# A change to a kernel

A Trainium2 kernel in raw Bass. Each change is traced through the code before it is run; then its result is given, and at the end why.

## The inputs

From the reference program:

~~~python
kernel_name = 'mk_cond_seq_d4_seqx_r2_28f49e'
~~~

The reference program's inputs, by name, type and shape:

~~~text
x: float32 [8, 512, 512]
cond_2048: float32 [8, 1024]
cond_1024: float32 [8, 512]
mask_BxS_ik0: int32 [8, 512]
mask_BxSx1_fk1: float32 [8, 512, 1]
mask_BxS_ff1: float32 [8, 512]
L0_cond_norm_scale: float32 [512]
L0_cond_norm_bias: float32 [512]
L0_cond_Wq: float32 [512, 512]
L0_cond_bq: float32 [512]
L0_cond_Wk: float32 [512, 512]
L0_cond_bk: float32 [512]
L0_cond_Wv: float32 [512, 512]
L0_cond_bv: float32 [512]
L0_cond_film_emb_W: float32 [1024, 1024]
L0_cond_film_emb_b: float32 [1024]
L0_cond_film_norm_scale: float32 [512]
L0_cond_film_norm_bias: float32 [512]
L0_cond_film_out_W: float32 [512, 512]
L0_cond_film_out_b: float32 [512]
L1_cond_ln_w: float32 [512]
L1_cond_ln_b: float32 [512]
L1_cond_Wq: float32 [512, 512]
L1_cond_bq: float32 [512]
L1_cond_Wk: float32 [512, 512]
L1_cond_bk: float32 [512]
L1_cond_Wv: float32 [512, 512]
L1_cond_bv: float32 [512]
L1_cond_W_emb: float32 [1024, 1024]
L1_cond_b_emb: float32 [1024]
L1_cond_ln2_w: float32 [512]
L1_cond_ln2_b: float32 [512]
L1_cond_W_out: float32 [512, 512]
L1_cond_b_out: float32 [512]
L2_cond_norm_w: float32 [512]
L2_cond_norm_b: float32 [512]
L2_cond_q_w: float32 [512, 512]
L2_cond_q_b: float32 [512]
L2_cond_k_w: float32 [512, 512]
L2_cond_k_b: float32 [512]
L2_cond_v_w: float32 [512, 512]
L2_cond_v_b: float32 [512]
L2_cond_emb_w: float32 [1024, 1024]
L2_cond_emb_b: float32 [1024]
L2_cond_sb_norm_w: float32 [512]
L2_cond_sb_norm_b: float32 [512]
L2_cond_out_w: float32 [512, 512]
L2_cond_out_b: float32 [512]
L3_cond_norm1_g: float32 [512]
L3_cond_norm1_b: float32 [512]
L3_cond_norm2_g: float32 [512]
L3_cond_norm2_b: float32 [512]
L3_cond_Wx: float32 [1024, 512]
L3_cond_bx: float32 [1024]
L3_cond_Wz: float32 [1024, 512]
L3_cond_bz: float32 [1024]
L3_cond_Wf: float32 [512, 1024]
L3_cond_bf: float32 [512]
L3_cond_Wada: float32 [1536, 1024]
L3_cond_bada: float32 [1536]
L3_cond_Wc1: float32 [1024, 1024]
L3_cond_bc1: float32 [1024]
L3_cond_Wc2: float32 [1024, 1024]
L3_cond_bc2: float32 [1024]
L3_cond_Wdbc1: float32 [96, 1024]
L3_cond_Wdt1: float32 [1024, 64]
L3_cond_bdt1: float32 [1024]
L3_cond_Alog1: float32 [1024, 16]
L3_cond_Dp1: float32 [1024]
L3_cond_Wdbc2: float32 [96, 1024]
L3_cond_Wdt2: float32 [1024, 64]
L3_cond_bdt2: float32 [1024]
L3_cond_Alog2: float32 [1024, 16]
L3_cond_Dp2: float32 [1024]
~~~

## The kernel

This version passes the check below. Parts that the changes do not touch are left out, as marked.

~~~python
import concourse.bass as bass
from concourse import mybir
from contextlib import ExitStack
F32 = mybir.dt.float32
I32 = mybir.dt.int32
ALU = mybir.AluOpType
ACT = mybir.ActivationFunctionType
AX = mybir.AxisListType
P = 128
B = 8
T = 512
D = 512
E = 1024
N = 16
R = 64
TT = T // P
DT = D // P
ET = E // P
EPS = 1e-5
NEG = -1.0e30
SP_CAP = 40.0
NW, NB, BQ, BK, FS, FH, N2W, N2B = range(8)
# ... lines 23 to 29 stand in the diff
        for engine in set(self.by):
            self.per[engine] = self.by.count(engine)
        self.n = len(self.by)
    def full(self, b, name, k=0):
        return (b + 1) * self.n + self.first[name] + k + 1
    def drained(self, b, name, k=0):
        at = self.first[name] + k
        engine = self.by[at]
        return engine, (b + 1) * self.per[engine] + self.by[: at + 1].count(engine)
    def before(self, b, name, k, ring):
        at = self.first[name] + k - ring
        if at >= 0:
            engine = self.by[at]
# ... lines 43 to 48 stand in the diff
    def take(self, name):
        self.held.append(self.nc.alloc_semaphore(name=name))
# ... lines 51 to 55 left out
def prologue(nc, sems, d, mod_all, banks):
    with ExitStack() as ctx:
        sb = lambda n, s, t=F32: ctx.enter_context(nc.sbuf_tensor("pro_" + n, s, t))
# ... lines 59 to 73 left out
        full, drained, mod_step, ada_ready = sem("full"), sem("drained"), sem("mod_step"), sem("ada_ready")
# ... lines 75 to 77 left out
        with nc.Block() as block:
# ... lines 79 to 151 left out
            def _(dve):
# ... lines 153 to 187 left out
                for s in range(2):
                    for m in range(8):
# ... lines 190 to 193 left out
                        dve.tensor_copy(fused[i % 2][:, :], banks[3 + i % 2][:, :]).then_inc(fused_ready, 1)
                dve.wait_ge(fused_full, 18)
                dve.tensor_tensor(mod_all["bzc"][:, :], banks[5][:, 0:16], mod_all["ssm_cols"][:, BC:BC + 16], ALU.add)
def attention_layer(nc, sems, d, mod_all, banks, layer, x_in, x_out):
    H = (16, 8, 16)[layer]
# ... lines 199 to 209 stand in the diff
    HG = 4
    NG = H // HG
    UNITS = TT * H
    with ExitStack() as ctx:
        sb = lambda n, s, t=F32: ctx.enter_context(nc.sbuf_tensor(pre + n, s, t))
# ... lines 215 to 217 left out
        rows = sb("rows", [P, 3, D])
# ... lines 219 to 221 left out
        keep_in = sb("keep_in", [P, B * TT], I32 if layer == 0 else F32)
        keep = sb("keep", [P, B * TT])
# ... lines 224 to 235 stand in the diff
        y_stats = sb("y_stats", [P, TT, 6])
        y_mv = sb("y_mv", [P, TT, 2])
        y_rstd = sb("y_rstd", [P, TT])
        k_max = sb("k_max", [P, DT])
        k_sum = sb("k_sum", [P, DT])
        q_max = sb("q_max", [P, TT, H])
        q_sum = sb("q_sum", [P, TT, H])
# ... lines 243 to 253 stand in the diff
        x_loaded = [sem(f"x_loaded{j}") for j in range(2)]
        mask_loaded = [sem(f"mask_loaded{j}") for j in range(2)]
        x_stored = [sem(f"x_stored{j}") for j in range(2)]
        psum_full = sem("psum_full")
        drained = {"act": sem("act_drained"), "dve": sem("dve_drained")}
        mask_ready, stats_ready, mv_ready = sem("mask_ready"), sem("stats_ready"), sem("mv_ready")
        var_ready, rstd_ready, xn_ready, xb_ready = sem("var_ready"), sem("rstd_ready"), sem("xn_ready"), sem("xb_ready")
        k_max_ready, k_exp_ready, rk_ready = sem("k_max_ready"), sem("k_exp_ready"), sem("rk_ready")
        k_norm_ready = sem("k_norm_ready")
        q_max_ready, q_sub_ready, q_exp_ready = sem("q_max_ready"), sem("q_sub_ready"), sem("q_exp_ready")
        q_sum_ready, v_ready, out_ready = sem("q_sum_ready"), sem("v_ready"), sem("out_ready")
# ... lines 265 to 267 left out
        pt_full, pt_ready, pv_done, y_drained = sem("pt_full"), sem("pt_ready"), sem("pv_done"), sem("y_drained")
        def wait_bank(pe, b, name, k):
# ... lines 270 to 288 stand in the diff
        def transposes(pe, b, name, src):
            for k in range(4):
                wait_bank(pe, b, name, k)
                for i in range(4):
                    last = pe.transpose(bank_of(name, k)[:, i * P:(i + 1) * P], src[:, i, k * P:(k + 1) * P],
                                        ident[:, :])
                last.then_inc(psum_full, 1)
        def project_t(pe, b, name, weight):
            for m in range(DT):
                wait_bank(pe, b, name, m)
                for k in range(DT):
                    last = pe.matmul(bank_of(name, m)[:, :], weight[:, k, m * P:(m + 1) * P], xn_t[:, k, :],
                                     start=(k == 0), stop=(k == DT - 1))
                last.then_inc(psum_full, 1)
        def project(pe, b, name, src_t, weight):
            for t in range(TT):
                wait_bank(pe, b, name, t)
                for k in range(DT):
                    last = pe.matmul(bank_of(name, t)[:, :], src_t[:, k, t * P:(t + 1) * P], weight[:, k, :],
                                     start=(k == 0), stop=(k == DT - 1))
                last.then_inc(psum_full, 1)
        def attention_pe(pe, b):
            pe.wait_ge(*wait_drained(b, "Q", DT - 1))
            def scores(g):
                quad, t = g // TT, g % TT
                for i in range(HG):
                    if g > 0:
                        pe.wait_ge(s_drained, b * UNITS + g * HG + i - HG + 1)
                    head = slice(dh * i, dh * (i + 1))
# ... lines 318 to 399 left out
        with nc.Block() as block:
            @block.sync
            def _(sp):
# ... lines 403 to 408 left out
                sp.dma_start(rows[:, :, :].rearrange("p r n -> p (r n)"),
                             d["att_rows"][layer:layer + 1, :].broadcast_to([P, 3 * D])).then_inc(w_loaded, 16)
                sp.dma_start(ident[:, :], d["ident"]).then_inc(w_loaded, 16)
                sp.dma_start(block_mask[:, :], d["block_masks"][:, 1 if dh == 64 else 0, :]).then_inc(w_loaded, 16)
                sp.dma_start(keep_in[:, :], d[f"mask{layer}_t"]).then_inc(w_loaded, 16)
                def load(b, j):
# ... lines 415 to 449 stand in the diff
            def _(pool):
# ... lines 451 to 521 stand in the diff
                            wait_bank(pe, b, "A", g)
# ... lines 523 to 553 stand in the diff
                    dve.tensor_scalar(keep[:, :], keep_in[:, :], 1.0, None, ALU.not_equal).then_inc(const_ready, 1)
# ... lines 555 to 557 left out
                col = lambda v, k: cols[:, v * DT + k:v * DT + k + 1]
                def norm_stats(b, src, out, agg, stats_sem, agg_sem):
                    for t in range(TT):
                        dve.bn_stats(out[:, t, :], src[:, t, :]).then_inc(stats_sem, 1)
                    for t in range(TT):
# ... lines 563 to 569 stand in the diff
                                          ).then_inc(mask_ready, 1)
# ... lines 571 to 603 stand in the diff
                        dve.wait_ge(rk_ready, b + 1)
# ... lines 605 to 608 left out
                    for t in range(TT):
                        dve.wait_ge(psum_full, st.full(b, "V", t))
                        dve.tensor_tensor(v_tm[:, t, :], bank_of("V", t)[:, :], rows[:, 1, :], ALU.add
                                          ).then_inc(drained["dve"], 1)
                        dve.wait_ge(*wait_drained(b, "V", t))
                        dve.tensor_scalar(v_tm[:, t, :], v_tm[:, t, :], keep[:, bass.ds(b * TT + t, 1)], None, ALU.mult
                                          ).then_inc(v_ready, 1)
# ... lines 616 to 623 stand in the diff
                            dve.wait_ge(psum_full, st.full(b, "A", g))
                            if layer == 0:
                                ins = dve.tensor_tensor(attn[:, g, :], bank_of("A", g)[:, 0:P], block_mask[:, :],
                                                        ALU.mult)
                            else:
                                ins = dve.scalar_tensor_tensor(attn[:, g, :], bank_of("A", g)[:, 0:P],
                                                               k_sum[:, g:g + 1], block_mask[:, :], ALU.mult, ALU.mult)
                            ins.then_inc(drained["dve"], 1)
                        dve.wait_ge(q_sum_ready, 2 * b + 2)
                        for t in range(TT):
                            dve.wait_ge(psum_full, st.full(b, "Y", t))
                            dve.tensor_tensor(y[:, t, :].rearrange("p (h e) -> p h e", e=dh),
                                              bank_of("Y", t)[:, :].rearrange("p (h e) -> p h e", e=dh),
                                              q_sum[:, t, :].unsqueeze(2).broadcast_to([P, H, dh]), ALU.mult
# ... lines 638 to 656 stand in the diff
    plan = []
    for p in range(PARTS):
        plan += [(f"Z1{p}", 2, "act"), (f"O{p}", 1, "dve")]
# ... lines 660 to 662 left out
    st = Stages(plan)
    RING = 2
    def bank_of(name, k):
        return banks[6 if name[:2] == "Z1" else 7 if name[0] == "O" else 6 + (st.first[name] + k) % RING]
    GE = 4
    UNITS = 4
    STEPS = UNITS * N
# ... lines 670 to 673 left out
    with ExitStack() as ctx:
        sb = lambda n, s, t=F32: ctx.enter_context(nc.sbuf_tensor("ssm_" + n, s, t))
# ... lines 676 to 689 left out
        skip, xs, xn = work[:, 0], work[:, 1], work[:, 2]
        x = sb("x", [P, TT, D])
        xn_t = sb("xn_t", [P, DT, T])
# ... lines 693 to 709 left out
        w_loaded, const_ready, passed = sem("w_loaded"), sem("const_ready"), sem("passed")
        half_ready, w_out_loaded = sem("half_ready"), sem("w_out_loaded")
        x_loaded, x_stored, ada_loaded, gate_loaded = sem("x_loaded"), sem("x_stored"), sem("ada_loaded"), sem("gate_loaded")
        resid_stored, resid_loaded = sem("resid_stored"), sem("resid_loaded")
        ring_loaded = [sem(f"ring_loaded{i}") for i in range(2)]
        full = sem("full")
        drained = {"act": sem("act_drained"), "dve": sem("dve_drained")}
        stats_ready, mv_ready, var_ready, rstd_ready = sem("stats_ready"), sem("mv_ready"), sem("var_ready"), sem("rstd_ready")
        stats2_ready, mv2_ready, var2_ready, rstd2_ready = sem("stats2_ready"), sem("mv2_ready"), sem("var2_ready"), sem("rstd2_ready")
        xn_ready, xs_ready, xn2_ready, resid_ready = sem("xn_ready"), sem("xs_ready"), sem("xn2_ready"), sem("resid_ready")
# ... lines 720 to 724 left out
        silu_ready, gated, out_ready = sem("silu_ready"), sem("gated"), sem("out_ready")
        def wait_drained(b, name, k):
            engine, count = st.drained(b, name, k)
            return drained[engine], count
        def ring_count(b, name, i):
            return (b * 12 + (BUILT[name] * 4 + 4) + i + 1) * 16
        def batches(eng, before, body, after):
            before()
            body(0, True, False)
            with eng.Fori(1, B - 1) as b:
# ... lines 735 to 755 stand in the diff
                sp.dma_start(ident[:, :], d["ident"]).then_inc(w_loaded, 16)
# ... lines 757 to 759 left out
                sp.dma_start(bf_row[:, :], d["bf_row"].broadcast_to([P, D])).then_inc(w_loaded, 16)
# ... lines 761 to 836 left out
                def norms(b):
                    rsqrt(b, mv, rstd, mv_ready, var_ready, rstd_ready)
                    rsqrt(b, mv2, rstd2, mv2_ready, var2_ready, rstd2_ready)
                    rows = lambda row: row.unsqueeze(1).broadcast_to([P, TT, D])
                    pool.tensor_tensor(skip, xs, rows(bf_row[:, :]), ALU.add).then_inc(resid_ready, 1)
                    pool.wait_ge(resid_ready, b * 3 + 1)
                    pool.tensor_tensor(skip, skip, rows(ada[:, 2, :]), ALU.mult).then_inc(resid_ready, 1)
                    pool.wait_ge(resid_ready, b * 3 + 2)
                    pool.wait_ge(xn_ready, (b + 1) * TT)
                    pool.tensor_tensor(x[:, :, :], skip, x[:, :, :], ALU.add).then_inc(resid_ready, 1)
# ... lines 847 to 864 left out
                def body(b, first, last):
                    pool.wait_ge(resid_ready, (b + 1) * 3)
                    pool.wait_ge(full, st.full(b - 1, "T", DT - 1))
                    direction(b, 0)
                    if not last:
                        pool.wait_ge(x_loaded, (b + 2) * 16)
                        norms(b + 1)
                        pool.wait_ge(resid_ready, (b + 2) * 3)
                        pool.wait_ge(full, st.full(b, "T", DT - 1))
                    direction(b, 1)
# ... lines 875 to 878 left out
            def _(act):
# ... lines 880 to 885 left out
                def drain(b, name, k, out, func, bank=None, **kw):
                    act.wait_ge(full, st.full(b, name, k))
                    act.activation(out, bank_of(name, k if bank is None else bank)[:, :], func, **kw
                                   ).then_inc(drained["act"], 1)
# ... lines 890 to 898 left out
                    out = tile({"Z0": z[0], "Z1": z[1], "MX": mx}[name])
# ... lines 900 to 908 left out
                def norms(b):
                    for k in range(DT):
                        drain(b, "T", k, xn_t[:, k, :], ACT.Identity, scale=cols[:, G2 + k:G2 + k + 1],
                              bias=cols[:, B2 + k:B2 + k + 1])
# ... lines 913 to 946 left out
                def deltas(b, sums):
                    sums()
                    if not isinstance(b, int) or b >= 0:
                        act.wait_ge(gated, (b + 1) * ET)
                    act.wait_ge(*wait_drained(b, "Z0", ET - 1))
                    softplus((b + 1) * 2, direct=True)
                def before():
                    for j in range(2):
                        load_ring("Z0", j, j)
                    around_front(act, drained["act"], "act", lambda: norms(-1),
                                 lambda: [drain_tile(-1, "Z0", m, m % 2, "Z1") for m in range(ET)], deltas)
                def body(b, first, last):
                    act.wait_ge(dbu_ready, SPARE + b * STEPS)
                    unit(b, 0, 0, "Z1", "MX")
                    act.wait_ge(full, st.full(b, "Y00", 0))
                    unit(b, 0, 1, "MX", None if last else "Z0")
                    act.wait_ge(*wait_drained(b, "MX", ET - 1))
                    for m in range(ET):
# ... lines 965 to 977 stand in the diff
                        deltas(b, lambda: None)
                act.preload_act_table_set("natural_log_exp_and_others")
                batches(act, before, body, lambda: None)
            @block.tensor
            def _(pe):
                pe.sem_inc(turned, 1)
# ... lines 984 to 993 left out
                def norms(b):
                    pe.wait_ge(xn2_ready, (b + 2) * TT)
                    for k in range(DT):
                        wait_bank(b, "T", k)
                        for t in range(TT):
                            last = pe.transpose(bank_of("T", k)[:, t * P:(t + 1) * P], xn[:, t, k * P:(k + 1) * P], ident[:, :])
                        last.then_inc(full, 1)
# ... lines 1001 to 1024 left out
                def unit(b, s, g, name, first=False):
# ... lines 1026 to 1041 left out
                    if name == "Z1":
                        pe.wait_ge(*wait_drained(b - 1, "DL0", ET - 1))
                        for p in range(PARTS):
                            for j in range(2):
                                if 2 * p + j > 0:
                                    pe.wait_ge(*wait_drained(b, f"Z1{p if j else p - 1}", 1 - j))
# ... lines 1048 to 1054 stand in the diff
                            wait_bank(b, name, k)
                        pe.sem_inc(passed, 1)
                        base = st.drained(b, name, 0)[1]
# ... lines 1058 to 1075 left out
                        tile(-1, "Z0", m // 2, m % 2)
                def deltas(b, sums):
                    pe.wait_ge(*wait_drained(b, "Z0", ET - 1))
                    dbc(b, 0)
                    sums()
                    dbc_turned(b, 0)
                    dl(b, 0)
# ... lines 1083 to 1085 left out
                def body(b, first, last):
                    unit(b, 0, 0, "Z1", first)
                    sums(b, 0, 0)
                    unit(b, 0, 1, "MX")
                    pe.wait_ge(*wait_drained(b, f"Z1{PARTS - 1}", 1))
                    dbc(b, 1)
# ... lines 1092 to 1098 stand in the diff
                    dl(b, 1)
                    if not last:
                        pe.wait_ge(*wait_drained(b, "T", DT - 1))
                        pe.sem_inc(passed, 1)
                    unit(b, 1, 0, None)
                    sums(b, 1, 0)
# ... lines 1105 to 1120 stand in the diff
                batches(pe, before, body, after)
            @block.vector
            def _(dve):
                dve.sem_inc(added, TT)
                dve.sem_inc(scanned, SCANNED)
# ... lines 1126 to 1200 left out
                def unit(b, s, g, first=False):
# ... lines 1202 to 1226 left out
                    if (s, g) == (0, 0):
                        for n in range(2, N, 2):
                            scan(base + n, 0)
                            add(base + n - 1, n - 1)
                            scan(base + n + 1, 1)
# ... lines 1232 to 1238 stand in the diff
                            n = pair * 2
                            scan(base + n, 0)
                            add(base + n - 1, n - 1)
                            scan(base + n + 1, 1)
                            add(base + n, n)
                    add(base + N - 1, N - 1)
# ... lines 1245 to 1251 stand in the diff
                        dve.tensor_tensor(y_sum[:, g * GE + e, :], bank_of(f"Y{s}{g}", e)[:, :],
                                          y_sum[:, g * GE + e, :], ALU.add).then_inc(drained["dve"], 1)
                def gating(b, g):
                    dve.wait_ge(*wait_drained(b, f"Y1{g}", GE - 1))
                    for m in range(g * GE, (g + 1) * GE):
                        dve.wait_ge(silu_ready, b * ET + m + 1)
                        dve.tensor_tensor(mx[:, m, :], y_sum[:, m, :], mx[:, m, :], ALU.mult).then_inc(gated, 1)
                def deltas(b, sums):
                    dbc(b, 0, None if isinstance(b, int) and b < 0 else b * 32 + 32)
                    sums()
                    dbc_turned(b, 0)
                    softplus(b, 0, (b + 1) * 2)
                    dve.wait_ge(*wait_drained(b, "TC0", 0))
# ... lines 1265 to 1269 left out
                def body(b, first, last):
# ... lines 1271 to 1289 left out
                    unit(b, 1, 0)
                    sums(b, 1, 0)
# ... lines 1292 to 1300 stand in the diff
                    for t in range(TT):
                        output(B, t)
                batches(dve, before, body, after)
def program(nc, d, out):
    with ExitStack() as ctx:
        banks = [ctx.enter_context(nc.psum_tensor(f"bank{i}", [P, 512], F32)) for i in range(8)]
        sb = lambda n, s: ctx.enter_context(nc.sbuf_tensor(n, s, F32))
# ... lines 1308 to 1336 left out
    col = lambda a: a.reshape(-1, P).T
# ... lines 1338 to 1386 left out
~~~

## The check

Each version is built for the chip and then run in the instruction-level simulator with its race detector on. The run must end, and the outputs must be finite and agree with the reference within bounds. A version can fail by a data race, a semaphore race, a deadlock, NaN or inf, wrong values, a read of memory that it has not written, or a refusal by the build. The simulator fills memory that was never written with NaN and refuses most reads of bytes that still belong to an earlier tile. The race detector takes semaphore waits and drains, with what follows from them, as order. Queue order serves between TensorE's matmuls and transposes, except in the row-tile case below; on another engine it does not order a compute instruction's write after an earlier compute instruction's read, whatever the distance. It also counts as data races, when nothing orders them, two engines on one PSUM bank and 32-partition quadrant, reads included; two matmuls from different row tiles of one tiling mode into one bank and quadrant; and two Pool instructions in which different Q7 cores both read or both write the same 16 partitions, the cores being counted from each operand's start partition. A wait on an engine's compute instruction covers its earlier compute instructions. Most reads of SBUF or PSUM bytes last written under another tensor's name are refused, padding included.

## Change 1, to the kernel above

~~~diff
--- before.py
+++ after.py
@@ -23,7 +23,7 @@
 G2, B2, BX, BC, BZ, BDT, DPC = 0, 4, 8, 16, 32, 40, 56
 class Stages:
     def __init__(self, plan):
-        self.first, self.by, self.per = {}, [], {}
+        self.plan, self.first, self.by, self.per = plan, {}, [], {}
         for name, n, engine in plan:
             self.first[name] = len(self.by)
             self.by += [engine] * n
@@ -43,6 +43,16 @@
             return engine, (b + 1) * self.per[engine] + self.by[: at + 1].count(engine)
         engine = self.by[at + self.n]
         return engine, b * self.per[engine] + self.by[: at + self.n + 1].count(engine)
+def absent(stages, eng, semaphore, by, b, first, n=1):
+    plan = stages.plan
+    at = [i[0] for i in plan].index(first)
+    count = lambda part: sum(k for _, k, engine in part if by in ("pe", engine))
+    if not count(plan[at:at + n]):
+        return
+    before = (b + 1) * count(plan) + count(plan[:at])
+    if not isinstance(before, int) or before > 0:
+        eng.wait_ge(semaphore, before)
+    eng.sem_inc(semaphore, count(plan[at:at + n]))
 class LayerSemaphores:
     def __init__(self, nc):
         self.nc, self.held = nc, []
@@ -199,11 +209,11 @@
     dh = D // H
     linear = layer < 2
     if linear:
-        plan = [("T", 4, "act"), ("K", 4, "dve"), ("Q", 4, "dve"), ("V", 4, "dve"), ("TK", 4, "act"),
-                ("A", 4, "dve"), ("TQ", 4, "act"), ("Y", 4, "dve"), ("TY", 4, "act"), ("O", 4, "dve")]
+        plan = [("V", 4, "dve"), ("TK", 4, "act"), ("TQ", 4, "act"), ("A", 4, "dve"), ("Y", 4, "dve"),
+                ("T", 4, "act"), ("K", 4, "dve"), ("TY", 4, "act"), ("Q", 4, "dve"), ("O", 4, "dve")]
     else:
-        plan = [("T", 4, "act"), ("K", 4, "act"), ("Q", 4, "act"), ("V", 4, "dve"),
-                ("YT", 4, "dve"), ("TY", 4, "act"), ("O", 4, "dve")]
+        plan = [("V", 4, "dve"), ("YT", 4, "dve"), ("T", 4, "act"), ("K", 4, "act"),
+                ("TY", 4, "act"), ("Q", 4, "act"), ("O", 4, "dve")]
     st = Stages(plan)
     bank_of = lambda name, k: banks[(st.first[name] + k) % 8]
     pre = f"l{layer}_"
@@ -224,12 +234,12 @@
         mask_in = [sb(f"mask_in{j}", [P, T], I32 if layer == 0 else F32) for j in range(2)]
         mask_add = sb("mask_add", [P, T])
         x = [sb(f"x{j}", [P, TT, D]) for j in range(2)]
+        out = [sb(f"out{j}", [P, TT, D]) for j in range(2)]
         xn = sb("xn", [P, TT, D])
         xn_t = sb("xn_t", [P, DT, T])
         k_t = sb("k_t", [P, DT, T])
         v_tm = sb("v_tm", [P, TT, D])
         q_t = sb("q_t", [P, DT, T])
-        attn = sb("attn", [P, DT, P])
         stats = sb("stats", [P, TT, 6])
         mv = sb("mv", [P, TT, 2])
         rstd = sb("rstd", [P, TT])
@@ -243,11 +253,12 @@
         if linear:
             k_tm, q_tm, y = (sb(n, [P, TT, D]) for n in ("k_tm", "q_tm", "y"))
             h_t = sb("h_t", [P, DT, T])
+            attn = sb("attn", [P, DT, P])
         else:
             prob = sb("prob", [P, 2 * HG, T])
             prob_t = sb("prob_t", [P, 2, HG, TT, T])
             y_t = sb("y_t", [P, DT, T])
-            y, h_t = xn, xn_t
+            y, h_t = prob[:, 0:TT, :], prob[:, TT:2 * TT, :]
             s_max = sb("s_max", [P, TT * H])
         w_loaded, const_ready, passed = sem("w_loaded"), sem("const_ready"), sem("passed")
         half_ready = sem("half_ready")
@@ -270,19 +281,16 @@
             if linear:
                 engine, count = st.before(b, name, k, 8)
                 pe.wait_ge(drained[engine], count)
-            elif name == "T":
-                engine, count = st.drained(b - 1, "O", k)
-                pe.wait_ge(drained[engine], count)
-            elif name == "K":
-                engine, count = st.drained(b - 1, "TY", k)
-                pe.wait_ge(drained[engine], count)
-            elif name in ("Q", "V", "O"):
-                engine, count = st.drained(b, {"Q": "T", "V": "K", "O": "YT"}[name], k)
-                pe.wait_ge(drained[engine], count)
+            elif name in ("K", "TY", "Q", "O"):
+                pe.wait_ge(*wait_drained(b, {"K": "YT", "TY": "T", "Q": "K", "O": "TY"}[name], k))
+            elif name == "V":
+                pe.wait_ge(*wait_drained(b - 1, "O", k))
         def batches(eng, body):
-            with eng.Fori(0, B // 2) as pair:
+            with eng.Fori(0, B // 2 - 1) as pair:
                 for j in range(2):
-                    body(pair * 2 + j, pair, j)
+                    body(pair * 2 + j, pair, j, False)
+            body(B - 2, B // 2 - 1, 0, False)
+            body(B - 1, B // 2 - 1, 1, True)
         def wait_drained(b, name, k):
             engine, count = st.drained(b, name, k)
             return drained[engine], count
@@ -415,35 +423,23 @@
                     sp.dma_start(x[j][:, :, :], x_in[b].rearrange("(t p) n -> p t n", p=P)).then_inc(x_loaded[j], 16)
                     sp.dma_start(mask_in[j][:, :], d[f"mask{layer}"][b].broadcast_to([P, T])).then_inc(mask_loaded[j], 16)
                 load(0, 0)
+                load(1, 1)
+                def body(b, pair, j, more):
+                    if more:
+                        sp.wait_ge(xb_ready, b + 1)
+                        sp.sem_inc(passed, 1)
+                        sp.wait_ge(mask_ready, b + 2)
+                        sp.sem_inc(passed, 1)
+                        load(b + 2, j)
+                    sp.wait_ge(out_ready, (b + 1) * TT)
+                    sp.sem_inc(passed, 1)
+                    sp.dma_start(x_out[b].rearrange("(t p) n -> p t n", p=P), out[j][:, :, :]
+                                 ).then_inc(x_stored[j], 16)
                 with sp.Fori(0, B // 2 - 1) as pair:
                     for j in range(2):
-                        b = pair * 2 + j
-                        if j == 0:
-                            sp.wait_ge(x_stored[1], pair * 16 + 16)
-                            sp.sem_inc(passed, 1)
-                            sp.wait_ge(mask_ready, b + 1)
-                            sp.sem_inc(passed, 1)
-                            load(b + 1, 1)
-                        sp.wait_ge(out_ready, (b + 1) * TT)
-                        sp.sem_inc(passed, 1)
-                        sp.dma_start(x_out[b].rearrange("(t p) n -> p t n", p=P), x[j][:, :, :]
-                                     ).then_inc(x_stored[j], 16)
-                        if j == 0:
-                            sp.wait_ge(x_stored[0], pair * 16 + 32)
-                            sp.sem_inc(passed, 1)
-                            sp.wait_ge(mask_ready, b + 2)
-                            sp.sem_inc(passed, 1)
-                            load(b + 2, 0)
-                b = B - 2
-                sp.wait_ge(x_stored[1], B // 2 * 16)
-                sp.wait_ge(mask_ready, b + 1)
-                sp.sem_inc(passed, 1)
-                load(b + 1, 1)
+                        body(pair * 2 + j, pair, j, True)
                 for j in range(2):
-                    sp.wait_ge(out_ready, (b + j + 1) * TT)
-                    sp.sem_inc(passed, 1)
-                    sp.dma_start(x_out[b + j].rearrange("(t p) n -> p t n", p=P), x[j][:, :, :]
-                                 ).then_inc(x_stored[j], 16)
+                    body(B - 2 + j, B // 2 - 1, j, False)
                 for j in range(2):
                     sp.wait_ge(x_stored[j], B // 2 * 16 + 16)
             @block.gpsimd
@@ -451,71 +447,108 @@
                 pool.memset(minus_half[:, :], -0.5).then_inc(half_ready, 1)
                 pool.wait_ge(half_ready, 1)
                 pool.wait_ge(w_loaded, 9 * 16)
-                def body(b, pair, j):
+                def norms(b, pair, j):
                     pool.wait_ge(mv_ready, (b + 1) * TT)
                     pool.sem_inc(passed, 1)
                     pool.tensor_scalar(rstd[:, :], mv[:, :, 1], EPS, 0.0, ALU.add, ALU.add).then_inc(var_ready, 1)
                     pool.wait_ge(var_ready, b + 1)
                     pool.tensor_tensor(rstd[:, :], rstd[:, :], minus_half[:, :], ALU.pow).then_inc(rstd_ready, 1)
+                    pool.wait_ge(x_stored[j], pair * 16 + 16)
+                    pool.sem_inc(passed, 1)
                     pool.wait_ge(xn_ready, (b + 1) * TT)
-                    pool.tensor_tensor(x[j][:, :, :], x[j][:, :, :],
+                    pool.tensor_tensor(out[j][:, :, :], x[j][:, :, :],
                                        rows[:, 2, :].unsqueeze(1).broadcast_to([P, TT, D]), ALU.add
                                        ).then_inc(xb_ready, 1)
+                def body(b, pair, j, last):
+                    if not last:
+                        norms(b + 1, pair + j, 1 - j)
                     pool.wait_ge(y_mv_ready, (b + 1) * TT)
                     pool.sem_inc(passed, 1)
                     pool.tensor_scalar(y_rstd[:, :], y_mv[:, :, 1], EPS, 0.0, ALU.add, ALU.add).then_inc(y_var_ready, 1)
                     pool.wait_ge(y_var_ready, b + 1)
                     pool.tensor_tensor(y_rstd[:, :], y_rstd[:, :], minus_half[:, :], ALU.pow).then_inc(y_rstd_ready, 1)
+                norms(0, 0, 0)
                 batches(pool, body)
             @block.scalar
             def _(act):
-                act.sem_inc(drained["act"], st.per["act"])
                 act.wait_ge(w_loaded, 9 * 16)
                 col = lambda v, k: cols[:, v * DT + k:v * DT + k + 1]
                 def drain(b, name, k, out, func, **kw):
                     act.wait_ge(psum_full, st.full(b, name, k))
                     act.activation(out, bank_of(name, k)[:, :], func, **kw).then_inc(drained["act"], 1)
-                def body(b, pair, j):
+                def next_norms(b):
                     for k in range(DT):
                         drain(b, "T", k, xn_t[:, k, :], ACT.Identity, scale=col(NW, k), bias=col(NB, k))
+                def next_k(b):
+                    for k in range(DT):
+                        drain(b, "K", k, k_t[:, k, :], ACT.Identity, bias=col(BK, k))
+                def next_q(b):
+                    for k in range(DT):
+                        drain(b, "Q", k, q_t[:, k, :], ACT.Identity, bias=col(BQ, k))
+                def next_exps(b):
+                    act.wait_ge(k_max_ready, 2 * (b + 2))
+                    for k in range(DT):
+                        act.activation(k_t[:, k, :], k_t[:, k, :], ACT.Exp, bias=k_max[:, k:k + 1],
+                                       accum_out=k_sum[:, k:k + 1]).then_inc(k_exp_ready, 1)
+                    for t in range(TT):
+                        act.wait_ge(q_sub_ready, (b + 1) * TT + t + 1)
+                        act.activation(q_tm[:, t, :], q_tm[:, t, :], ACT.Exp).then_inc(q_exp_ready, 1)
+                def body(b, pair, j, last):
                     if linear:
-                        act.wait_ge(k_max_ready, 2 * (b + 1))
-                        for k in range(DT):
-                            act.activation(k_t[:, k, :], k_t[:, k, :], ACT.Exp, bias=k_max[:, k:k + 1],
-                                           accum_out=k_sum[:, k:k + 1]).then_inc(k_exp_ready, 1)
-                        for t in range(TT):
-                            act.wait_ge(q_sub_ready, b * TT + t + 1)
-                            act.activation(q_tm[:, t, :], q_tm[:, t, :], ACT.Exp).then_inc(q_exp_ready, 1)
                         for t in range(TT):
                             drain(b, "TK", t, k_tm[:, t, :], ACT.Copy)
                         for k in range(DT):
                             drain(b, "TQ", k, q_t[:, k, :], ACT.Copy)
                     else:
-                        for k in range(DT):
-                            drain(b, "K", k, k_t[:, k, :], ACT.Identity, bias=col(BK, k))
-                        for k in range(DT):
-                            drain(b, "Q", k, q_t[:, k, :], ACT.Identity, bias=col(BQ, k))
                         attention_act(act, b)
+                    if last:
+                        absent(st, act, drained["act"], "act", b, "T", 2)
+                    else:
+                        next_norms(b)
+                        if not linear:
+                            next_k(b)
                     for k in range(DT):
                         drain(b, "TY", k, h_t[:, k, :], ACT.Silu,
                               scale=mod_all["gain"][:, layer, k, bass.ds(b, 1)],
                               bias=mod_all["shift"][:, layer, k, bass.ds(b, 1)])
+                    if last:
+                        absent(st, act, drained["act"], "act", b, "Q", 1)
+                    elif linear:
+                        next_exps(b)
+                    else:
+                        next_q(b)
+                first = [i[0] for i in plan].index("T")
+                absent(st, act, drained["act"], "act", -1, plan[0][0], first)
+                next_norms(-1)
+                if not linear:
+                    next_k(-1)
+                absent(st, act, drained["act"], "act", -1, "TY", 1)
+                if linear:
+                    next_exps(-1)
+                else:
+                    next_q(-1)
                 batches(act, body)
             @block.tensor
             def _(pe):
-                pe.sem_inc(psum_full, st.n)
                 pe.wait_ge(w_loaded, 9 * 16)
                 wq, wk, wv, wo = w
-                def body(b, pair, j):
-                    pe.wait_ge(xn_ready, (b + 1) * TT)
+                def next_k(b):
+                    pe.wait_ge(xn_ready, (b + 2) * TT)
                     transposes(pe, b, "T", xn)
                     pe.wait_ge(*wait_drained(b, "T", DT - 1))
                     project_t(pe, b, "K", wk)
+                def next_q(b):
                     if linear:
                         project(pe, b, "Q", xn_t, wq)
-                        project(pe, b, "V", xn_t, wv)
+                    else:
+                        project_t(pe, b, "Q", wq)
+                def body(b, pair, j, last):
+                    project(pe, b, "V", xn_t, wv)
+                    if linear:
                         pe.wait_ge(k_norm_ready if layer == 0 else k_exp_ready, (b + 1) * DT)
                         transposes(pe, b, "TK", k_t)
+                        pe.wait_ge(q_exp_ready, (b + 1) * TT)
+                        transposes(pe, b, "TQ", q_tm)
                         pe.wait_ge(v_ready, (b + 1) * TT)
                         pe.wait_ge(*wait_drained(b, "TK", TT - 1))
                         for g in range(DT):
@@ -523,31 +556,41 @@
                             for t in range(TT):
                                 k_part, v_part = (i[:, t, g * P:(g + 1) * P] for i in (k_tm, v_tm))
                                 lhs_t, rhs = (v_part, k_part) if layer == 0 else (k_part, v_part)
-                                last = pe.matmul(bank_of("A", g)[:, 0:P], lhs_t, rhs, start=(t == 0),
-                                                 stop=(t == TT - 1))
-                            last.then_inc(psum_full, 1)
-                        pe.wait_ge(q_exp_ready, (b + 1) * TT)
-                        transposes(pe, b, "TQ", q_tm)
+                                last_ins = pe.matmul(bank_of("A", g)[:, 0:P], lhs_t, rhs, start=(t == 0),
+                                                     stop=(t == TT - 1))
+                            last_ins.then_inc(psum_full, 1)
                         pe.wait_ge(*wait_drained(b, "A", DT - 1))
                         pe.wait_ge(*wait_drained(b, "TQ", DT - 1))
                         for t in range(TT):
                             wait_bank(pe, b, "Y", t)
                             for g in range(DT):
-                                last = pe.matmul(bank_of("Y", t)[:, g * P:(g + 1) * P], q_t[:, g, t * P:(t + 1) * P],
-                                                 attn[:, g, :], start=True, stop=True)
-                            last.then_inc(psum_full, 1)
-                    else:
-                        project_t(pe, b, "Q", wq)
-                        project(pe, b, "V", xn_t, wv)
+                                last_ins = pe.matmul(bank_of("Y", t)[:, g * P:(g + 1) * P],
+                                                     q_t[:, g, t * P:(t + 1) * P], attn[:, g, :],
+                                                     start=True, stop=True)
+                            last_ins.then_inc(psum_full, 1)
+                    else:
                         attention_pe(pe, b)
+                    if last:
+                        absent(st, pe, psum_full, "pe", b, "T", 2)
+                    else:
+                        next_k(b)
                     pe.wait_ge(yn_ready, (b + 1) * TT)
                     transposes(pe, b, "TY", y)
+                    if last:
+                        absent(st, pe, psum_full, "pe", b, "Q", 1)
+                    else:
+                        next_q(b)
                     pe.wait_ge(*wait_drained(b, "TY", DT - 1))
                     project(pe, b, "O", h_t, wo)
+                first = [i[0] for i in plan].index("T")
+                absent(st, pe, psum_full, "pe", -1, plan[0][0], first)
+                next_k(-1)
+                absent(st, pe, psum_full, "pe", -1, "TY", 1)
+                next_q(-1)
+                absent(st, pe, psum_full, "pe", -1, "O", 1)
                 batches(pe, body)
             @block.vector
             def _(dve):
-                dve.sem_inc(drained["dve"], st.per["dve"])
                 dve.sem_inc(mask_ready, 1)
                 dve.wait_ge(w_loaded, 9 * 16)
                 if layer == 0:
@@ -563,7 +606,7 @@
                         dve.wait_ge(stats_sem, b * TT + t + 1)
                         dve.sem_inc(passed, 1)
                         dve.bn_aggr(agg[:, t, :], out[:, t, :]).then_inc(agg_sem, 1)
-                def body(b, pair, j):
+                def mask(b, pair, j):
                     dve.wait_ge(mask_loaded[j], pair * 16 + 16)
                     if layer == 0:
                         dve.tensor_scalar(mask_add[:, :], mask_in[j][:, :], 1.0, NEG, ALU.is_equal, ALU.mult
@@ -571,33 +614,44 @@
                     else:
                         dve.tensor_scalar(mask_add[:, :], mask_in[j][:, :], 1.0, 1.0e6, ALU.subtract, ALU.mult
                                           ).then_inc(mask_ready, 1)
+                def norms(b, pair, j):
+                    if linear:
+                        mask(b, pair, j)
                     dve.wait_ge(x_loaded[j], pair * 16 + 16)
                     norm_stats(b, x[j], stats, mv, stats_ready, mv_ready)
                     dve.wait_ge(rstd_ready, b + 1)
+                    if not isinstance(b, int) or b > 0:
+                        dve.wait_ge(psum_full, st.full(b - 2, "T", DT - 1))
                     for t in range(TT):
                         dve.tensor_scalar(xn[:, t, :], x[j][:, t, :], mv[:, t, 0:1], rstd[:, t:t + 1],
                                           ALU.subtract, ALU.mult).then_inc(xn_ready, 1)
-                    dve.wait_ge(mask_ready, b + 2)
-                    if linear:
-                        for k in range(DT):
-                            dve.wait_ge(psum_full, st.full(b, "K", k))
-                            dve.scalar_tensor_tensor(k_t[:, k, :], bank_of("K", k)[:, :], col(BK, k), mask_add[:, :],
-                                                     ALU.add, ALU.add).then_inc(drained["dve"], 1)
-                            dve.wait_ge(*wait_drained(b, "K", k))
-                            last = dve.reduce_max(k_max[:, k:k + 1], k_t[:, k, :], AX.X)
-                        last.then_inc(k_max_ready, 1)
-                        dve.wait_ge(k_max_ready, 2 * b + 1)
-                        dve.tensor_scalar(k_max[:, :], k_max[:, :], -1.0, None, ALU.mult).then_inc(k_max_ready, 1)
-                        for t in range(TT):
-                            dve.wait_ge(psum_full, st.full(b, "Q", t))
-                            dve.tensor_tensor(q_tm[:, t, :], bank_of("Q", t)[:, :], rows[:, 0, :], ALU.add
-                                              ).then_inc(drained["dve"], 1)
-                            dve.wait_ge(*wait_drained(b, "Q", t))
-                            heads = q_tm[:, t, :].rearrange("p (h e) -> p h e", e=dh)
-                            dve.tensor_reduce(q_max[:, t, :], heads, AX.X, ALU.max).then_inc(q_max_ready, 1)
-                            dve.wait_ge(q_max_ready, b * TT + t + 1)
-                            dve.tensor_tensor(heads, heads, q_max[:, t, :].unsqueeze(2).broadcast_to([P, H, dh]),
-                                              ALU.subtract).then_inc(q_sub_ready, 1)
+                def next_k(b):
+                    dve.wait_ge(mask_ready, b + 3)
+                    for k in range(DT):
+                        dve.wait_ge(psum_full, st.full(b, "K", k))
+                        dve.scalar_tensor_tensor(k_t[:, k, :], bank_of("K", k)[:, :], col(BK, k), mask_add[:, :],
+                                                 ALU.add, ALU.add).then_inc(drained["dve"], 1)
+                        dve.wait_ge(*wait_drained(b, "K", k))
+                        last = dve.reduce_max(k_max[:, k:k + 1], k_t[:, k, :], AX.X)
+                    last.then_inc(k_max_ready, 1)
+                    dve.wait_ge(k_max_ready, 2 * b + 3)
+                    dve.tensor_scalar(k_max[:, :], k_max[:, :], -1.0, None, ALU.mult).then_inc(k_max_ready, 1)
+                def next_q(b):
+                    for t in range(TT):
+                        dve.wait_ge(psum_full, st.full(b, "Q", t))
+                        dve.tensor_tensor(q_tm[:, t, :], bank_of("Q", t)[:, :], rows[:, 0, :], ALU.add
+                                          ).then_inc(drained["dve"], 1)
+                        dve.wait_ge(*wait_drained(b, "Q", t))
+                        heads = q_tm[:, t, :].rearrange("p (h e) -> p h e", e=dh)
+                        dve.tensor_reduce(q_max[:, t, :], heads, AX.X, ALU.max).then_inc(q_max_ready, 1)
+                        dve.wait_ge(q_max_ready, (b + 1) * TT + t + 1)
+                        dve.tensor_tensor(heads, heads, q_max[:, t, :].unsqueeze(2).broadcast_to([P, H, dh]),
+                                          ALU.subtract).then_inc(q_sub_ready, 1)
+                def body(b, pair, j, last):
+                    if not linear:
+                        mask(b, pair, j)
+                    if not last:
+                        norms(b + 1, pair + j, 1 - j)
                     if linear:
                         dve.wait_ge(k_exp_ready, (b + 1) * DT)
                         dve.reciprocal(k_sum[:, :], k_sum[:, :]).then_inc(rk_ready, 1)
@@ -616,8 +670,9 @@
                     if linear:
                         for t in range(TT):
                             dve.wait_ge(q_exp_ready, b * TT + t + 1)
-                            last = dve.reduce_sum(q_sum[:, t, :], q_tm[:, t, :].rearrange("p (h e) -> p h e", e=dh), AX.X)
-                        last.then_inc(q_sum_ready, 1)
+                            last_ins = dve.reduce_sum(q_sum[:, t, :], q_tm[:, t, :].rearrange("p (h e) -> p h e", e=dh),
+                                                      AX.X)
+                        last_ins.then_inc(q_sum_ready, 1)
                         dve.wait_ge(q_sum_ready, 2 * b + 1)
                         dve.reciprocal(q_sum[:, :, :], q_sum[:, :, :]).then_inc(q_sum_ready, 1)
                         for g in range(DT):
@@ -638,19 +693,33 @@
                                               ).then_inc(drained["dve"], 1)
                         dve.wait_ge(*wait_drained(b, "Y", TT - 1))
                     else:
+                        dve.wait_ge(mask_ready, b + 2)
                         attention_dve(dve, b)
                     norm_stats(b, y, y_stats, y_mv, y_stats_ready, y_mv_ready)
                     dve.wait_ge(y_rstd_ready, b + 1)
                     for t in range(TT):
                         dve.tensor_scalar(y[:, t, :], y[:, t, :], y_mv[:, t, 0:1], y_rstd[:, t:t + 1],
                                           ALU.subtract, ALU.mult).then_inc(yn_ready, 1)
+                    if last:
+                        absent(st, dve, drained["dve"], "dve", b, "T", 2)
+                        absent(st, dve, drained["dve"], "dve", b, "Q", 1)
+                    elif linear:
+                        next_k(b)
+                        next_q(b)
                     dve.wait_ge(xb_ready, b + 1)
                     for t in range(TT):
                         dve.wait_ge(psum_full, st.full(b, "O", t))
-                        ins = dve.tensor_tensor(x[j][:, t, :], bank_of("O", t)[:, :], x[j][:, t, :], ALU.add)
-                        ins.then_inc(drained["dve"], 1)
+                        dve.tensor_tensor(out[j][:, t, :], bank_of("O", t)[:, :], out[j][:, t, :], ALU.add
+                                          ).then_inc(drained["dve"], 1)
                     dve.wait_ge(*wait_drained(b, "O", TT - 1))
                     dve.sem_inc(out_ready, TT)
+                first = [i[0] for i in plan].index("T")
+                absent(st, dve, drained["dve"], "dve", -1, plan[0][0], first)
+                norms(0, 0, 0)
+                if linear:
+                    next_k(-1)
+                    next_q(-1)
+                absent(st, dve, drained["dve"], "dve", -1, "O", 1)
                 batches(dve, body)
 def ssm_layer(nc, sems, d, mod_all, banks, x_in, x_out):
     PARTS = 4
@@ -735,21 +804,12 @@
                 body(b, False, False)
             body(B - 1, False, True)
             after()
-        def absent(eng, name, by, b, first, n):
-            at = [i[0] for i in plan].index(first)
-            count = lambda stages: sum(k for _, k, engine in stages if by in ("pe", engine))
-            if not count(plan[at:at + n]):
-                return
-            before = (b + 1) * count(plan) + count(plan[:at])
-            if before > 0:
-                eng.wait_ge(name, before)
-            eng.sem_inc(name, count(plan[at:at + n]))
         def around_front(eng, name, by, norms, columns, deltas):
-            absent(eng, name, by, -1, "Z10", 13)
+            absent(st, eng, name, by, -1, "Z10", 13)
             norms()
-            absent(eng, name, by, -1, "DL1", 2)
+            absent(st, eng, name, by, -1, "DL1", 2)
             columns()
-            deltas(-1, lambda: absent(eng, name, by, -1, "Y11", 1))
+            deltas(-1, lambda: absent(st, eng, name, by, -1, "Y11", 1))
         with nc.Block() as block:
             @block.sync
             def _(sp):
@@ -965,13 +1025,13 @@
                         act.activation(mx[:, m, :], mx[:, m, :], ACT.Silu).then_inc(silu_ready, 1)
                     act.preload_act_table_set("natural_log_exp_and_others")
                     if last:
-                        absent(act, drained["act"], "act", b, "T", 1)
+                        absent(st, act, drained["act"], "act", b, "T", 1)
                     else:
                         norms(b)
                     softplus(b * 2 + 1)
                     unit(b, 1, 0, None)
                     if last:
-                        absent(act, drained["act"], "act", b, "Z0", 1)
+                        absent(st, act, drained["act"], "act", b, "Z0", 1)
                         unit(b, 1, 1, None)
                     else:
                         unit(b, 1, 1, "Z0", "Z1")
@@ -1048,7 +1108,7 @@
                                 tile(b, "Z1", p, j)
                                 turn(p, j, not first)
                             if first:
-                                absent(pe, full, "pe", b, f"O{p}", 1)
+                                absent(st, pe, full, "pe", b, f"O{p}", 1)
                         return
                     if name:
                         for k in range(RING):
@@ -1092,7 +1152,7 @@
                     sums(b, 0, 1)
                     dbc_turned(b, 1)
                     if last:
-                        absent(pe, full, "pe", b, "T", 1)
+                        absent(st, pe, full, "pe", b, "T", 1)
                         pe.wait_ge(*wait_drained(b, "TC1", 0))
                     else:
                         norms(b)
@@ -1105,16 +1165,16 @@
                     if last:
                         pe.wait_ge(*wait_drained(b, "Y10", GE - 1))
                         unit(b, 1, 1, None)
-                        absent(pe, full, "pe", b, "Z0", 2)
+                        absent(st, pe, full, "pe", b, "Z0", 2)
                         sums(b, 1, 1)
-                        absent(pe, full, "pe", b, "TC0", 2)
+                        absent(st, pe, full, "pe", b, "TC0", 2)
                     else:
                         unit(b, 1, 1, "Z0")
                         deltas(b, lambda: sums(b, 1, 1))
                 def after():
                     pe.wait_ge(gated, B * ET)
                     for t in range(TT):
-                        absent(pe, full, "pe", B, f"Z1{t}", 1)
+                        absent(st, pe, full, "pe", B, f"Z1{t}", 1)
                         if t > 0:
                             pe.wait_ge(*wait_drained(B, f"O{t - 1}", 0))
                         output(B, t)
@@ -1232,7 +1292,7 @@
                             if n % 4 == 0 and not first:
                                 output(b, n // 4 - 1)
                             elif n % 4 == 0:
-                                absent(dve, drained["dve"], "dve", b, f"O{n // 4 - 1}", 1)
+                                absent(st, dve, drained["dve"], "dve", b, f"O{n // 4 - 1}", 1)
                             add(base + n, n)
                     else:
                         with dve.Fori(1, N // 2) as pair:
@@ -1245,7 +1305,7 @@
                     if (s, g) == (0, 0) and not first:
                         output(b, PARTS - 1)
                     elif (s, g) == (0, 0):
-                        absent(dve, drained["dve"], "dve", b, f"O{PARTS - 1}", 1)
+                        absent(st, dve, drained["dve"], "dve", b, f"O{PARTS - 1}", 1)
                 def sums(b, s, g):
                     for e in range(GE):
                         dve.wait_ge(full, st.full(b, f"Y{s}{g}", e))
@@ -1292,9 +1352,9 @@
                     unit(b, 1, 1)
                     gating(b, 0)
                     if last:
-                        absent(dve, drained["dve"], "dve", b, "DBC0", 1)
+                        absent(st, dve, drained["dve"], "dve", b, "DBC0", 1)
                         last_sums(b)
-                        absent(dve, drained["dve"], "dve", b, "TC0", 2)
+                        absent(st, dve, drained["dve"], "dve", b, "TC0", 2)
                     else:
                         deltas(b, lambda: last_sums(b))
                 def after():
~~~

### Trace

**Step 1. Hunks in order.**
- `Stages` keeps `plan`. A module-level `absent` takes `stages` and replaces the local one in `ssm_layer`.
- The attention plans are rotated. T, K and Q of stage b now serve batch b+1, and the first index of every stage changes, with its PSUM bank.
- `out[j]` is added (2 x 8 KiB). `attn` moves to the linear branch. In layer 2, `y` and `h_t` become slices of `prob`.
- `wait_bank` for layer 2 gets new partners. `batches` peels the last two batches.
- sync: loads wait on `xb_ready` and `mask_ready`, and stores come from `out[j]`.
- Pool, Activation, TensorE and Vector bodies prefetch the next norm, T, K and Q. The initial `sem_inc(..., st.n)` and `sem_inc(..., st.per[...])` calls go.
- ssm call sites pass `st`.

**Step 2. Stage counts, linear layers.** Offsets are V 0, TK 4, TQ 8, A 12, Y 16, T 20, K 24, TY 28, Q 32, O 36, with n = 40. On TensorE at b = -1, `absent` adds 20, T and K bring 28, the absent TY 32, Q 36, the absent O 40. `full(0,"V",0)` is 41, which is the next increment. Activation owns TK, TQ, T, TY (16): 8 absent, T 12, absent TY 16. Vector owns V, A, Y, K, Q, O (24): 12 absent, K 16, Q 20, absent O 24. The body on each engine issues its stages in plan order. At b = 7 the absent T, K and Q are added on the three engines by matching `absent` calls. The counts agree.

**Step 3. Linear banks.** Does V(0) reuse a bank too early? `before(0,"V",0,8)` gives at = -8, so position 32, Q0, and a wait of Vector's count 17 (V, A, Y, K = 16, plus 1). Bank 0 last held Q0 of stage -1, so that is the right tenant. T0 at -1 is position 20, its partner is A0 with count 5, and the absent 12 meets it. This is closed by `pe.wait_ge(drained[engine], count)`.

**Step 4. Linear operands overwritten early.** `xn_t` is written by `next_norms(b)` after `psum_full` reaches T(b). V(b) and Q(b-1) precede T(b) on TensorE, and the PSUM page of the Trainium skill says that matmuls complete in program order. `xn` is rewritten in `norms(b)` after `st.full(b - 2, "T", DT - 1)`, which is the transpose of batch b-1. `k_t`, `q_tm` and `attn` are rewritten after K(b), Q(b) and A(b) are full, past TK(b), TQ(b) and Y(b-1). None of these races.

**Step 5. `x` and `out`.** Pool writes `out[j]` after `x_stored[j]` reaches pair*16+16. At pair 0 this needs an initial 16. The earlier code waited for `x_stored[1]` at 16 before any store on it, and the final wait is still `B // 2 * 16 + 16`, that is four stores plus 16, so that increment sits in left-out lines. `load(b + 2, j)` waits for `xb_ready` b+1, Pool's last read of x[j], and Vector's reads of x[j] precede it through `xn_ready`. The mask buffer is covered by `mask_ready` b+2, with the initial 1. Batch 0 counts 2 and batch 1 counts 3, so this fits.

**Step 6. Space in layer 2.** The visible large tensors are w 32768, rows 6144, x and out 32768, xn, xn_t, k_t, v_tm and q_t 40960, masks 6144, prob 16384, prob_t 65536, y_t 8192: 208896 bytes. `ident` and `block_mask`, by their uses, add about 1024; small statistics, keep tensors and columns add roughly 1500. That is about 211400 against about 208 KiB (usable in the SBUF page), with `mod_all` on top at perhaps 1 KiB. It is tight but under, and some shapes stand in left-out lines. The moved `attn` returns 2048 bytes here. The sum does not show a refusal.

**Step 7. Stage counts, layer 2.** Offsets are V 0, YT 4, T 8, K 12, TY 16, Q 20, O 24, n = 28. Activation owns T, K, TY, Q: 16 per stage. At b = -1 Activation's first `absent` covers V and YT, counts 0 and returns. T makes `drained["act"]` 4, K 8, the absent TY 12, and `next_q(-1)` 16. The q_t of batch 0 is therefore complete at the value 16, which is `drained(-1,"Q",3)`: 0*16 + 16.

**Step 8. Who waits on Q in layer 2?** The unchanged `attention_pe` begins

`pe.wait_ge(*wait_drained(b, "Q", DT - 1))`

and it is called from the new body as `attention_pe(pe, b)`. For b = 0 this is `drained(0,"Q",3)` = (0+1)*16 + 16 = 32. Can Activation reach 32 before TensorE passes? Its body at b = 0 is `attention_act(act, b)`, then `next_norms(0)` (T, 17 to 20), `next_k(0)` (K, 21 to 24), TY (25 to 28), `next_q(0)` (Q, 29 to 32). T drains only after `st.full(0,"T",k)`, and TensorE issues T(0) in `next_k(b)`, which stands after `attention_pe(pe, b)` on the same queue. Q(0) is issued later still, after `transposes(pe, b, "TY", y)`. So TensorE waits for 32 while the increments from 17 on need matmuls behind that wait.

**Step 9. Could something else raise it?** The plan assigns YT to Vector, and `absent` for Activation in body(0) runs only when `last`. The removed `act.sem_inc(drained["act"], st.per["act"])` gave the first 16, now replaced by the prologue's own 16. The diff has no hunk between line 288 and line 415, so the wait keeps `b`. Parts of `attention_act` are left out, but under the old plan (T, K, Q, TY, also 16 per batch) the same semaphore's count served exact drain waits, so extra increments there are not indicated. Nothing prints a route to 32.

**Step 10. Other layer 2 places, briefly.** T in banks 0 to 3 now has no `wait_bank` partner, so it relies on attention's own waits, whose lines are left out. `y` and `h_t` inside `prob` also rest on left-out lines. Neither is reached before batch 0's attention begins. `next_q(b)` uses `xn_t` after its T wait, which is sound. The ssm `absent` calls compute the same numbers as before, with a guard for a register count.

**Step 11. Weighing.** Layers 0 and 1 close on the printed lines. In layer 2 the first batch meets a wait for the value 32 while the semaphore can only stand at 16, since T(0), K(0), TY(0) and Q(0) sit behind that wait on TensorE. This holds on every schedule. The left-out space remainder (a build refusal) and T's missing bank wait are possible but less certain. The forecast is a deadlock at the start of layer 2's attention: the stage shift of Q was not carried into `attention_pe`.

Verdict before the run: it deadlocks (chance of passing: 4 in 100).

### Result

The version deadlocked.

~~~text
DeadlockException: Deadlock detected!
simulate(): machine quiescent with 23 timeline(s) still parked — deadlock:
  Core 0: DVE waits for PE, PE waits for ACT, ACT waits for DVE.
  The program has branches, so an instruction said to be still to come may never run.
  Core 0: DVE is stuck at I-10410 (EventSemaphore, just before kernel.py:378): l2_s_full (Sem136) is 0 and must be >= 1. PE I-7106 (Matmult, kernel.py:326) would add 1, but PE is stuck at it; 255 more instructions would add to it.
  Core 0: PE is stuck at I-7106 (Matmult, kernel.py:326): l2_act_drained (Sem112) is 16 and must be >= 32. ACT I-6243 (Activation, kernel.py:478) would add 1, but comes 128 instructions after I-5983, where ACT is stuck; 53 more instructions would add to it.
  Core 0: ACT is stuck at I-5983 (Activation
~~~

## Trying a fix

Step 8 found it. PE's `l2_act_drained`, 16 and needing 32, is `wait_drained(b, "Q", DT - 1)` in `attention_pe` at b = 0. ACT and DVE are parked behind it; the last ACT line is cut. The operand needed is Q of stage b - 1, whose count is 16.

~~~diff
--- before.py
+++ after.py
@@ -317,5 +317,5 @@
                 last.then_inc(psum_full, 1)
         def attention_pe(pe, b):
-            pe.wait_ge(*wait_drained(b, "Q", DT - 1))
+            pe.wait_ge(*wait_drained(b - 1, "Q", DT - 1))
             def scores(g):
                 quad, t = g // TT, g % TT
~~~

For batch 0 the wait becomes 16, which `next_q(-1)` reaches; for batch b it is 16b + 16, after that batch's K and Q drains in Activation order. Nothing behind the wait is needed to raise it. Layers 0 and 1 do not call `attention_pe`. The remaining risk is a fault the deadlock hid: T has no bank partner in layer 2, and the bank use and `prob` slices rest on left-out attention lines. A pass is likely. Chance of passing: 84 in 100.

The patched version failed with a data race.

~~~text
PsumBankConflict: PSUM bank conflict (core 0): PE WRITE(bank0) and the earlier DVE READ(bank0) both use PSUM bank 0, partitions 0-31, and nothing orders them: the earlier instruction is DVE instruction #1257 and engine PE is only synchronized with DVE instructions through #1243. Two engines may not access one 2048-byte PSUM bank within the same 32-partition quadrant at the same time, reads included and whether or not their bytes overlap (here partitions 0-127 on DVE and 0-127 on PE): the bank is one single-ported RAM per partition and the hardware does not arbitrate. On trn2 the NEFF runs to completion and NRT reports TRAINIUM_NC_ERROR_TYPE_PSUM_COLLISION (NRT_EXEC_COMPLETED_WITH_ERR, code 1004), a colliding read can return corrupted data and a colliding Activation or DVE write is mostly dropped; measured for every pairing of a PE write, an Activation read or write and a DVE read or write in one block, clean across quadrants and across banks. Order the two with a semaphore wait, or put them on different banks. (neuron-cc's scheduler fences such pairs, in a pass concourse does not run
~~~

### A second try, on top of the first

The first fault is gone; its patch uncovered another. The message, cut at its end, has PE writing bank 0 after DVE #1257 reads it, with PE synchronized through #1243. If #1243 is the last `xn` write of `norms(0, 0, 0)`, layer 2 then has one mask, four `bn_stats`, four `bn_aggr` and four `xn` writes, to #1256; #1257 is the drain of V(0), t = 0. The rotated plan puts V in banks 0 to 3 and Q in 4 to 7; the old plan had them the other way round. The first group of `scores` skips `s_drained`, so it likely relied on the Q wait to free banks 0 to 3. A wait for V's four drains is missing; Q's stays, for the operands and banks 4 to 7. `attention_pe` is the place, before any score matmul.

~~~diff
--- before.py
+++ after.py
@@ -318,4 +318,5 @@
         def attention_pe(pe, b):
             pe.wait_ge(*wait_drained(b - 1, "Q", DT - 1))
+            pe.wait_ge(*wait_drained(b, "V", TT - 1))
             def scores(g):
                 quad, t = g // TT, g % TT
~~~

The new wait covers all four reads of V before a score matmul writes banks 0 to 3. It adds no cycle: Vector's mask, `norms(b + 1)` and V drains need only earlier batches, loads, Pool and V matmuls already issued. For batch 0 the count is 12 + 4. The later T in the same banks should follow the score reads through the probabilities that attention consumes, but that rests on left-out lines, as does any further bank overlap. Chance of passing: 83 in 100.

The patched version passed the check.

Both repairs together pass the check; the patched version was not run on a chip. The pass bears out V's drains as the missing order. The message names only bank 0, and one wait covers all four drains, so the run does not show that the first score group writes banks 0 to 3: its bank choice stands in left-out lines. It cures both faults and keeps the prefetch, but gives up any overlap of the first score matmuls with V's drains. T in layer 2 still has no partner in `wait_bank`; its order rests on left-out lines.

## Why change 1 failed

The first rule comes from the code: a wait must not ask for increments that depend on work behind that wait on the same queue. In the passing kernel `project_t(pe, b, "Q", wq)` stood before `attention_pe(pe, b)`, so the wait for Q of stage b could be met.

The second rule is the PSUM page's in the Trainium skill: two engines need an order between their accesses to one bank and 32-partition quadrant, a read included. That one Q wait had done two jobs. It covered the operand, and Q's drains freed banks 0 to 3, where the first scores, as inferred from the message and the pass, then wrote. After the rotation, the wait corrected to stage `b - 1` covers the operand, but V holds those banks, so each job needs its own wait.

A chip would hang on the first fault: the Trainium skill's page on debugging hangs names unsatisfiable semaphore waits as a cause (not run). On the second it could report a bank collision and return corrupted data, if the accesses met.

The trace in hindsight. Step 8 decided the deadlock, and steps 2 and 7 hold in their counts. The trace missed the second fault: step 10 looked at T's banks and not at V's, which now hold banks 0 to 3 when attention begins. The deadlock hid it.

Step 10 is false in "Neither is reached before batch 0's attention begins": `next_k(-1)` issues the T transposes, without a bank wait, in the prologue. Step 1 is false in "the first index of every stage changes, with its PSUM bank": O keeps its first index (36 in the linear layers, 24 in layer 2) and its banks, and some moved stages keep their banks too (TQ, A and Q in the linear layers, T and K in layer 2). Neither touches the deadlock.

The run reached layer 2, so step 6's doubt about a build refusal is settled. Step 6 took the shape of `w` from left-out lines, step 5 the initial `x_stored` increment, and steps 9 and 10 parts of attention. Step 10's doubt about T brought no failure: the patched version still gives T no `wait_bank` partner, and it passed the check.

To carry over. When a stage is moved to serve the next batch, find every wait that names it, unchanged helper functions included. At the first trip, check that the count asked for does not depend on instructions behind that wait. Then ask which banks the old wait also freed, and which stage holds them now.
